# A change to a kernel

A Trainium2 kernel in raw Bass. Each change is traced through the code before it is run; then its result is given, and at the end why.

## The inputs

From the reference program:

~~~python
kernel_name = 'mk_metaformer_d4_conv_nchw256_r4_406051'
~~~

The reference program's inputs, by name, type and shape:

~~~text
x: float32 [8, 64, 16, 16]
L0_conv_Wq: float32 [64, 64]
L0_conv_bq: float32 [64]
L0_conv_Wk: float32 [64, 64]
L0_conv_bk: float32 [64]
L0_conv_Wv: float32 [128, 64]
L0_conv_bv: float32 [128]
L0_conv_Wf: float32 [64, 64]
L0_conv_bf: float32 [64]
L0_conv_bn_gamma: float32 [64]
L0_conv_bn_beta: float32 [64]
L0_conv_bn_mean: float32 [64]
L0_conv_bn_var: float32 [64]
L0_ffn_router_w: float32 [8, 64]
L0_ffn_w1: float32 [8, 64, 64]
L0_ffn_b1: float32 [8, 64]
L0_ffn_w2: float32 [8, 64, 64]
L0_ffn_b2: float32 [8, 64]
L1_conv_qkv_w: float32 [192, 64]
L1_conv_qkv_b: float32 [192]
L1_conv_fc_w: float32 [4, 4]
L1_conv_fc_b: float32 [4]
L1_conv_ln_g: float32 [16]
L1_conv_ln_b: float32 [16]
L1_conv_proj_w: float32 [64, 64]
L1_conv_proj_b: float32 [64]
L1_ffn_gate_w: float32 [64, 16]
L1_ffn_gate_b: float32 [16]
L1_ffn_w1: float32 [16, 64, 128]
L1_ffn_w2: float32 [16, 64, 128]
L1_ffn_w3: float32 [16, 128, 64]
L2_conv_phi_w: float32 [24, 256]
L2_conv_phi_b: float32 [24]
L2_conv_rms_w: float32 [256]
L2_conv_alpha_pre: float32 [1]
L2_conv_alpha_post: float32 [1]
L2_conv_alpha_res: float32 [1]
L2_conv_conv_w: float32 [64, 64, 3, 3]
L2_conv_conv_b: float32 [64]
L2_ffn_router_w: float32 [8, 64]
L2_ffn_w1: float32 [8, 64, 64]
L2_ffn_b1: float32 [8, 64]
L2_ffn_w2: float32 [8, 64, 64]
L2_ffn_b2: float32 [8, 64]
L3_conv_codebook: float32 [256, 64]
L3_ffn_gate_w: float32 [64, 8]
L3_ffn_gate_b: float32 [8]
L3_ffn_W1: float32 [8, 64, 128]
L3_ffn_b1: float32 [8, 128]
L3_ffn_W2: float32 [8, 128, 64]
L3_ffn_b2: float32 [8, 64]
~~~

## The kernel

This version passes the check below. Parts that the changes do not touch are left out, as marked.

~~~python
import concourse.bass as bass
from concourse import mybir
from contextlib import ExitStack
B, C, H, W = 8, 64, 16, 16
P = 128
NT = B * H * W // P
HALF = NT // 2
NPIX = H * W
DILS = (1, 2, 4, 8)
PADX = 8
CODES = 256
EPS_C, EPS_T = 1e-6, 1e-5
MOE = [dict(E=8, D2=64, act="gelu", skip=True, norm=True, swiglu=False),
       dict(E=16, D2=128, act="silu", skip=False, norm=True, swiglu=True),
       dict(E=8, D2=64, act="gelu", skip=True, norm=True, swiglu=False),
       dict(E=8, D2=128, act="gelu", skip=False, norm=False, swiglu=False)]
# ... lines 17 to 36 left out
WSCALE = 64.0
CSCALE = 16.0
SPREAD = [0, 2]
# ... lines 40 to 43 left out
SPLIT_COLS = 512
# ... lines 45 to 52 left out
    at, where = 0, {}
# ... lines 54 to 57 left out
def metaformer(nc: bass.Bass, dram, codebook, out):
    fp32, fp16, i32, u32 = mybir.dt.float32, mybir.dt.float16, mybir.dt.int32, mybir.dt.uint32
# ... lines 60 to 63 left out
    with ctx:
# ... lines 65 to 68 left out
        packs, K = {}, {}
# ... lines 70 to 81 left out
        packs["half"] = sb("pack_half", [P, width], fp16)[:, :]
        for name, (at, rows, cols) in where.items():
            K[name] = packs["half"][0:rows, at:at + cols]
        at, _, cols = where["sel0"]
        K["sel0_rows"] = packs["half"][0:P, at:at + cols]
        WH, WL = {}, {}
        for _, name in SPLIT + [("", "mix"), ("", "projs")]:
# ... lines 89 to 91 left out
        res = sb("res", [P, NT, C])
        base = sb("base", [P, NT, C])
        xn = sb("xn", [P, NT, C])
        xt = sb("xt", [P, NT, 2, C], fp16)
        xs = sb("xs", [P, NT * P], fp16)
        bst = sb("bst", [P, NT, 6])
        mean = sb("mean", [P, NT])
        gap = sb("gap", [P, NT])
        veps = sb("veps", [P, 64])
        rstd = sb("rstd", [P, 64])
        seed = sb("seed", [P, 64], i32)
# ... lines 103 to 128 left out
        stk = q1
# ... lines 130 to 132 left out
        fx = sb("fx", [P, NT, C])
# ... lines 134 to 165 left out
        HIGH_LAG, LAG, PLAIN_LAG = 2, 5, 3
# ... lines 167 to 174 left out
        bank = [ctx.enter_context(nc.psum_tensor(f"bank{i}", [P, 512], fp32)) for i in range(8)]
        loaded = {pk: sem("loaded_" + pk) for pk in packs}
        S = {n: sem(n) for n in (
            "vec_step src_ready high_ready low_ready halves_T chan_act chan_vec weight_scaled weight_high weight_low_pool weight_low_vec "
            "consts_set qkv_out qkv_in sq_ready qk_normed q_T q_chan kv_out kv_sq "
            "norm_begun kvn_out heads_ready gate_out gmax_ready gexp_ready gated wf_in wf_out "
            "logits_out sub_ready exp_ready comb_ready comb_T comb_act comb_vec b2_ready "
            "h_out act_out cb_out weighted out_added routed b2_both acc_copied acc_T skip_added unit_high unit_low_vec unit_low_pool second_out acc_in "
# ... lines 183 to 187 left out
        chunks = 4
        SPL = ["ln0", "ln1", "ln2", "stk", "fln", "ln3", "ln4", "ln5", "ln6", "ln7"]
        TRN = [x for x in SPL if x != "ln4"]
# ... lines 191 to 194 left out
        def added_before(m):
            return chunks * sum(units[a] for a in DIRECT if a < m)
# ... lines 197 to 201 left out
        AFTER_MOE = ("ln2", "ln4", "ln6")
# ... lines 203 to 214 left out
        def _(sp):
# ... lines 216 to 223 left out
        def _(pool):
# ... lines 225 to 231 left out
            def weight_lows(names):
                for name in names:
# ... lines 234 to 236 left out
                    for at in range(0, cols, SPLIT_COLS):
                        part = slice(at, min(at + SPLIT_COLS, cols))
# ... lines 239 to 280 left out
            nc.gpsimd.tensor_tensor(base[:, :, :], base[:, :, :], fx[:, :, :], ALU.add).then_inc(S["conv_added"], 1)
# ... lines 282 to 289 left out
        def _(act):
            for pk in ("c0", "half", "c1", "m0", "l1", "m2", "w2"):
                act.dma_start(packs[pk], dram[pk]).then_inc(loaded[pk], 16)
            def high(name, c, src=xn):
                act.wait_ge(S["src_ready"], chunks * SPL.index(name) + c + 1)
                nc.scalar.activation(xt[:, 4 * c:4 * c + 4, 0, :], src[:, 4 * c:4 * c + 4, :], ACT.Copy)\
                    .then_inc(S["high_ready"], 1)
            def split(name, between=None):
                src = {"stk": stk, "fln": fx}.get(name, xn)
                for c in range(2 if name in AFTER_MOE else 0, chunks):
                    high(name, c, src)
                if between:
                    between()
                if name in TRN:
# ... lines 304 to 309 stand in the diff
                if done >= 2:
                    act.wait_ge(S["acc_T"], done - 1)
                nc.scalar.activation(acc_out[:, c % 2, :], bank[6 + c % 2][:, 0:256], ACT.Copy)\
                    .then_inc(S["acc_copied"], 1)
# ... lines 314 to 316 left out
            def moe(m):
                cfg = MOE[m]
                E = cfg["E"]
                for h in range(2):
                    act.wait_ge(S["sub_ready"], 2 * m + h + 1)
                    t = slice(HALF * h, HALF * h + HALF)
                    nc.scalar.activation(rp[:, t, 0:E], rl[:, t, 0:E], ACT.Exp).then_inc(S["exp_ready"], 1)
                load_table(ACT.Silu if cfg["swiglu"] else ACT.Gelu)
                if m in SPREAD:
                    act.wait_ge(S["comb_T"], 2 * SPREAD.index(m) + 1)
                    nc.scalar.activation(cT[0:2 * E, 0:1024], bank[4][0:2 * E, :].bitcast(fp16), ACT.Copy)\
                        .then_inc(S["comb_act"], 1)
                N = chunks * units[m]
                if m == 3:
                    for k in range(N):
# ... lines 332 to 335 left out
                        for dst, done in ((g, "act_out"), (gh, "unit_high")):
                            nc.scalar.activation(dst[:, n % DEPTH, :], bank[k % 4][:, :], ACT.Gelu,
                                                 bias=K["b1_3"][:, k % units[m]:k % units[m] + 1],
                                                 scale=1 / WSCALE).then_inc(S[done], 1)
# ... lines 340 to 459 left out
        def _(dve):
            V = nc.vector
            steps = [0]
            def seq(ins):
                steps[0] += 1
                ins.then_inc(S["vec_step"], 1)
                dve.wait_ge(S["vec_step"], steps[0])
            def bc(ap, n):
                return ap.unsqueeze(len(ap.shape)).broadcast_to(list(ap.shape) + [n])
            def row(ap, n):
                return ap.unsqueeze(1).broadcast_to([ap.shape[0], n] + list(ap.shape[1:]))
            def rsqrt(dst, src, n):
                bits = seed[:, 0:n]
                seq(V.tensor_scalar(bits, src.bitcast(i32), 1, None, ALU.arith_shift_right))
                seq(V.tensor_scalar(dst.bitcast(i32), bits, -1.0, float(0x5F1FFFF9), ALU.mult, ALU.add))
                tmp, part = bits.bitcast(fp32), step_part[:, 0:n]
                seq(V.scalar_tensor_tensor(tmp, dst, -0.703952253, dst, ALU.mult, ALU.mult))
                seq(V.tensor_tensor(tmp, tmp, src, ALU.mult))
                seq(V.scalar_tensor_tensor(dst, tmp, 1.68191391, dst, ALU.add, ALU.mult))
                V.scalar_tensor_tensor(tmp, dst, -1.0, dst, ALU.mult, ALU.mult)
                seq(V.tensor_scalar_mul(part, dst, 3.0 / 8))
                seq(V.tensor_tensor(tmp, tmp, src, ALU.mult))
                seq(V.scalar_tensor_tensor(tmp, tmp, 10.0 / 3, tmp, ALU.add, ALU.mult))
                seq(V.scalar_tensor_tensor(dst, tmp, 5.0, part, ALU.add, ALU.mult))
            def low(name, c, src=xn):
                t = slice(4 * c, 4 * c + 4)
# ... lines 486 to 576 stand in the diff
                dve.wait_ge(S["vec_step"], steps[0] - 1)
            def routing(m):
                cfg = MOE[m]
                E = cfg["E"]
                rank = row(K["rank8" if E == 8 else "rank16"], HALF)
# ... lines 582 to 595 stand in the diff
                    dve.wait_ge(S["vec_step"], steps[0] - 1 + h)
                    V.tensor_tensor(L, L, bc(d[0], E), ALU.subtract).then_inc(S["sub_ready"], 1)
                for h, (L, _, Kk, _, _) in enumerate(A):
                    dve.wait_ge(S["sub_ready"], 2 * m + h + 1)
                    alternate(V.scalar_tensor_tensor(Kk, L, 0.0, rank, ALU.is_equal, ALU.mult))
                for (_, _, Kk, _, _), d in zip(A, D):
# ... lines 602 to 658 left out
            def moe(m):
                cfg = MOE[m]
                routing(m)
                U = units[m]
                N = chunks * U
# ... lines 664 to 670 left out
            def turned_units(m):
                U, N = units[m], chunks * units[m]
                def residual(c):
                    done = SPREAD.index(m) * chunks + c
# ... lines 675 to 680 left out
                def add_skip(c):
                    t = slice(4 * c, 4 * c + 4)
                    V.tensor_tensor(res[:, t, :], res[:, t, :], xn[:, t, :], ALU.add).then_inc(S["skip_added"], 1)
                for k in range(N):
# ... lines 685 to 708 left out
                    if k == 8:
                        dve.wait_ge(S["acc_in"], SPREAD.index(m) * chunks + 1)
                        for step in range(4):
                            early_norm(step)
                    if k == 12:
                        dve.wait_ge(S["acc_in"], SPREAD.index(m) * chunks + 2)
                        for step in range(4, 8):
                            early_norm(step)
                    if k > 12:
                        for step in range(3 * k - 31, 3 * k - 28):
                            early_norm(step)
# ... lines 720 to 730 stand in the diff
                dve.wait_ge(S["second_out"], first_unit[m] + j + 1)
                if j >= 1:
                    dve.wait_ge(S["out_added"], added_before(m) + j)
                for t in range(4):
                    x = 4 * c + t
                    last = V.scalar_tensor_tensor(res[:, x, :], bank[4 + j % 4][:, 64 * t:64 * t + 64],
                                                  rp[:, x, e:e + 1], res[:, x, :], ALU.mult, ALU.add)
                last.then_inc(S["out_added"], 1)
            def gated_units(m):
                U, N, n0 = units[m], chunks * units[m], first_unit[m]
                for k in range(N + LAG + 1):
                    if k < N:
                        dve.wait_ge(S["act_out"], n0 + k + 1)
# ... lines 744 to 751 stand in the diff
                        early_norm(k - LAG - U)
                    if LAG + 2 * U <= k < LAG + 2 * U + 20:
                        if k == LAG + 2 * U:
                            dve.wait_ge(S["out_added"], added_before(m) + 2 * U)
                        early_norm(k - LAG - 2 * U + 4)
                    if k == LAG + 2 * U + 24:
                        dve.wait_ge(S["src_ready"], chunks * SPL.index(f"ln{2 * m + 2}") + 2)
                        low(f"ln{2 * m + 2}", 0)
# ... lines 760 to 765 stand in the diff
                    if k < N and not low_on_pool(m, k):
                        n = n0 + k
                        dve.wait_ge(S["unit_high"], added_before(m) + k + 1)
                        V.tensor_tensor(gl[:, n % DEPTH, :], g[:, n % DEPTH, :], gh[:, n % DEPTH, :],
                                        ALU.subtract).then_inc(S["unit_low_vec"], 1)
# ... lines 771 to 781 left out
                seq(V.tensor_scalar_mul(projs[:, :], K["projw"], K["lng"]))
# ... lines 783 to 792 left out
            def phi_sums():
                dve.wait_ge(loaded["l2"], 16)
                seq(V.tensor_tensor(phig[:, :, :], K["phi"].rearrange("p (k n) -> p k n", n=4), row(K["rms"], 24),
# ... lines 796 to 802 stand in the diff
                    V.scalar_tensor_tensor(WL[name], K[name], WSCALE, WH[name], ALU.mult, ALU.subtract)\
                        .then_inc(S["weight_low_vec"], 1)
            dve.wait_ge(loaded["c0"], 16)
            for n in range(8):
                dve.wait_ge(S["qkv_out"], n + 1)
                V.scalar_tensor_tensor(qkv[:, 2 * n:2 * n + 2, :],
                                       bank[n % 4][:, :].rearrange("p (t c) -> p t c", c=256), 1 / WSCALE,
                                       row(K["bqkv"], 2), ALU.mult, ALU.add).then_inc(S["qkv_in"], 1)
# ... lines 811 to 866 left out
            xR = K["xR"].rearrange("p (t c) -> p t c", c=C)
            for j in range(2):
                t = slice(8 * j, 8 * j + 8)
                dve.wait_ge(S["wf_out"], j + 1)
# ... lines 871 to 884 stand in the diff
                src = bank[n % 4][:, 0:384].rearrange("p (t c) -> p t c", c=192)
                V.scalar_tensor_tensor(q1[:, t, :], src[:, :, 0:64], 1 / WSCALE, row(K["qkvb"][:, 0:64], 2),
                                       ALU.mult, ALU.add)
                V.scalar_tensor_tensor(kvx[:, 1, PADX + 2 * n:PADX + 2 * n + 2, :, :].rearrange("p t a c -> p t (a c)"),
                                       src[:, :, 64:192], 1 / WSCALE, row(K["qkvb"][:, 64:192], 2), ALU.mult, ALU.add)\
                    .then_inc(S["kv1_in"], 1)
            dve.wait_ge(S["kv1_in"], 8)
            dve.wait_ge(S["pb_out"], 1)
            V.tensor_tensor(pbias[:, :], bank[4][:, 0:64], K["projb"], ALU.add).then_inc(S["pbias_in"], 1)
            dve.wait_ge(S["pads_set"], 8)
            for n, (r, i) in enumerate(LOGIT_ORDER):
                if r != 1:
                    dve.wait_ge(S["shift_in"], 2 * (SHIFTS.index((i, r)) + 1))
# ... lines 898 to 928 left out
            for i in range(4):
# ... lines 930 to 945 left out
                if i == 0:
                    part = tops_mem[:, :].rearrange("p (i s g) -> p i s g", i=4, s=3)
# ... lines 948 to 961 left out
            for c in range(chunks):
                x = slice(4 * c, 4 * c + 4)
                V.tensor_tensor(s3[:, 3, x, :, :], s3[:, 3, x, :, :], bc(total[:, 3, x, :], 8), ALU.mult)\
                    .then_inc(S["src_ready"], 1)
            dve.wait_ge(S["src_ready"], chunks * SPL.index("stk") + chunks)
# ... lines 967 to 989 left out
            for c in range(chunks):
                q = slice(16 * c, 16 * c + 16)
                V.tensor_tensor(f3[:, q, :], f3[:, q, :], bc(rstd[:, q], 16), ALU.mult).then_inc(S["src_ready"], 1)
            dve.wait_ge(S["src_ready"], chunks * SPL.index("fln") + chunks)
            split("fln")
            dve.wait_ge(S["proj_out"], 1)
            for h in range(2):
                t = slice(8 * h, 8 * h + 8)
# ... lines 998 to 1006 stand in the diff
            seq(V.tensor_scalar_mul(pooled[:, :], bank[6][:, P:P + 64], 1.0 / NPIX))
            seq(V.tensor_tensor(cbs[:, :], pooled[:, :], pooled[:, :], ALU.mult))
            seq(V.tensor_reduce(sc[:, 0:1], cbs[:, :], AX, ALU.add))
            seq(V.tensor_scalar(sc[:, 0:1], sc[:, 0:1], 1.0 / 64, 1e-20, ALU.mult, ALU.add))
            rsqrt(sc[:, 1:2], sc[:, 0:1], 1)
            dve.wait_ge(S["norm_out"], 1)
            seq(V.tensor_scalar_mul(code_norm[:, 0, :], bank[1][0:1, 0:CODES], WSCALE ** -2))
            V.scalar_tensor_tensor(code_norm[:, 1, :], bank[1][0:1, 0:CODES], WSCALE ** -2, code_norm[:, 0, :],
                                   ALU.mult, ALU.subtract).then_inc(S["norm_set"], 1)
# ... lines 1016 to 1021 left out
            for step in range(40):
# ... lines 1023 to 1036 left out
                seq(total)
                seq(V.reciprocal(rs4[:, :], rs4[:, :]))
                seq(V.tensor_tensor(v, v, bc(rs4[:, :], 4), ALU.mult))
            seq(V.tensor_reduce(sc[:, 4:5], hx[:, 8:24:5], AX, ALU.add))
# ... lines 1041 to 1049 stand in the diff
                for x in (2 * n, 2 * n + 1):
                    dve.wait_ge(S["nd_ready"], x + 1)
                    V.max(mx8[:, x, :], nd[:, x, :]).then_inc(S["max_ready"], 1)
                for x in (2 * n, 2 * n + 1):
                    dve.wait_ge(S["max_ready"], x + 1)
                    V.max_index(ix8[:, x, :], mx8[:, x, :], nd[:, x, :]).then_inc(S["idx_ready"], 1)
            for c in range(chunks):
                t = slice(4 * c, 4 * c + 4)
                dve.wait_ge(S[f"gathered{c}"], 16 * 4)
# ... lines 1059 to 1069 stand in the diff
            T = nc.tensor
            ident = K["ident"]
            def transposed(name):
                for j in range(2):
                    if name in AFTER_MOE:
                        pe.wait_ge(S["acc_in"], chunks * SPREAD.index(AFTER_MOE.index(name)) + 3 + j)
# ... lines 1076 to 1087 stand in the diff
            def keep_warm(n, unused=7):
                for _ in range(n):
                    T.matmul(bank[unused][:, :], xs[:, 0:P], xs[:, 0:512], start=True, stop=True)
            def warm_for_norm(s, n):
                pe.wait_ge(S["norm_begun"], s + 1)
                keep_warm(n, unused=2)
            def split_weights(name):
                if name in POOL_LOWS:
                    pe.wait_ge(S["weight_low_pool"], POOL_LOWS.index(name) + 1)
                else:
                    pe.wait_ge(S["weight_low_vec"], VEC_LOWS.index(name) + 1)
            def moe(m):
                cfg = MOE[m]
                E, U = cfg["E"], units[m]
                sel = K["sel3" if m == 3 else "sel0"]
                N = chunks * U
# ... lines 1104 to 1106 left out
                def first(k):
                    n, c, un = n0 + k, k // U, k % U
                    hb = 2 if cfg["swiglu"] else 4
                    if k >= hb:
                        if m == 3:
                            pe.wait_ge(S["unit_high"], added_before(3) + k - hb + 1)
# ... lines 1113 to 1118 left out
                    for name, dst in names:
                        T.matmul(dst[:, :], WH[name][:, P * un:P * un + P], x, start=True, stop=False)
                        mm = T.matmul(dst[:, :], WL[name][:, P * un:P * un + P], x, start=False, stop=True)
                    mm.then_inc(S["h_out"], 1)
# ... lines 1123 to 1128 left out
                def second(k):
# ... lines 1130 to 1138 left out
                    for part, a in ((gh, 0), (gl, 1)):
# ... lines 1140 to 1142 left out
                        for t in range(4):
                            for b, w in ((0, WH), (1, WL)):
                                mm = T.matmul(out_bank[:, 64 * t:64 * t + 64],
# ... lines 1146 to 1150 left out
                    mm.then_inc(S["second_out"], 1)
                def tile_pairs(ap):
                    return ap.rearrange("p (u h k) -> p h u k", h=2, k=P)
                def turned_second(k):
                    n, c, un = n0 + k, k // U, k % U
                    acc = bank[6 + c % 2]
                    if un == 0:
                        if SPREAD.index(m) * chunks + c >= 2:
                            pe.wait_ge(S["acc_in"], SPREAD.index(m) * chunks + c - 1)
# ... lines 1160 to 1165 left out
                    for h in range(2):
                        mm = T.matmul(acc[64 * h:64 * h + 64, 0:256], K[f"w2_{m}"][:, 64 * un:64 * un + 64],
                                      tile_pairs(gw[:, n % DEPTH, :])[:, h], start=False, stop=(un == U - 1),
                                      skip_group_check=True)
                    mm.then_inc(S["second_out"], 1)
                def turn_back(c):
                    done = SPREAD.index(m) * chunks + c
                    pe.wait_ge(S["acc_copied"], done + 1)
                    for u in range(2):
# ... lines 1175 to 1189 stand in the diff
                if m in SPREAD:
                    for j in range(2):
                        pe.wait_ge(S["comb_ready"], 2 * SPREAD.index(m) + j + 1)
                        for x in range(8):
                            mm = T.transpose(bank[4 + j][0:2 * E, :].bitcast(fp16)[:, P * x:P * x + P],
                                             c2[:, 8 * j + x, 0:2 * E], K["identh"])
                        mm.then_inc(S["comb_T"], 1)
                    keep_warm(6)
                    pe.wait_ge(S["comb_act"], SPREAD.index(m) + 1)
                    pe.wait_ge(S["comb_vec"], SPREAD.index(m) + 1)
                    pe.wait_ge(S["b2_ready"], SPREAD.index(m) + 1)
# ... lines 1201 to 1224 left out
                for k in range(N + LAG):
                    if early_units <= k + ahead < N:
                        first(k + ahead)
                    if k >= LAG:
                        second(k - LAG)
            pe.wait_ge(loaded["half"], 16)
# ... lines 1231 to 1239 stand in the diff
                    mm = project(bank[n % 4][:, 256 * e:256 * e + 256], 2 * n + e, "wqkv")
                mm.then_inc(S["qkv_out"], 1)
            keep_warm(22, unused=5)
            for j in range(4):
                if j % 2 == 0:
                    pe.wait_ge(S["qk_normed"], j // 2 + 1)
                for e in range(2):
                    for h in range(2):
                        tt = 2 * (2 * j + e) + h
                        mm = T.matmul(bank[4][64 * h:64 * h + 64, P * j:P * j + P], qkv[:, tt, 64:128],
                                      qkv[:, tt, 128:256], start=(j == 0 and e == 0), stop=(j == 3 and e == 1),
                                      skip_group_check=True)
            mm.then_inc(S["kv_out"], 1)
            for i in range(HALF):
# ... lines 1254 to 1259 left out
                mm = T.transpose(bank[6 + i // 4][:, P * (i % 4):P * (i % 4) + P],
                                 q1[:, 2 * i:2 * i + 2, :], ident)
                if i % 4 == 3:
                    mm.then_inc(S["q_T"], 1)
            pe.wait_ge(S["q_chan"], 2)
            keep_warm(14, unused=7)
            for n, (bd, b0) in enumerate(((bdg, 2), (bdc, 0))):
                pe.wait_ge(S["heads_ready"], n + 1)
                for j in range(4):
                    mm = T.matmul(bank[b0 + j // 2][:, 256 * (j % 2):256 * (j % 2) + 256], bd[:, j, :, :].rearrange("p a c -> p (a c)"),
                                  qC[:, 2 * j:2 * j + 2, :], start=True, stop=True)
                mm.then_inc(S["gate_out"], 1)
# ... lines 1272 to 1274 left out
            for j in range(2):
                for x in range(8):
                    for h in range(2):
                        q = slice(64 * h, 64 * h + 64)
                        mm = T.matmul(bank[j][q, 64 * x:64 * x + 64],
                                      qkg[q, :, :].rearrange("p j (y x) -> p (j y) x", x=W)[:, :, 8 * j + x],
                                      wfs[q, :], start=True, stop=True, skip_group_check=True)
                mm.then_inc(S["wf_out"], 1)
            warm_for_norm(1, 20)
            transposed("ln1")
            moe(0)
# ... lines 1286 to 1301 stand in the diff
            for n, (i, r) in enumerate(SHIFTS):
                if n >= 4:
                    pe.wait_ge(S["shift_in"], 2 * (n - 3))
                at = P * (2 * i + r // 2)
                T.matmul(bank[4 + n % 4][:, :], K["shift"][:, at:at + P],
# ... lines 1307 to 1311 left out
            for c in range(8):
                mm = T.matmul(bank[0][:, 0:384], ident, products[:, :, :, c], start=(c == 0), stop=(c == 7))
            mm.then_inc(S["logit_summed"], 1)
            for m in range(9):
                pe.wait_ge(S["value_product"], m + 1)
                for s in range(3):
                    mm = T.matmul(bank[2 + m // 3][:, 0:256], ident, slots[m % 6][:, 256 * s:256 * s + 256],
                                  start=(m % 3 == 0 and s == 0), stop=(m % 3 == 2 and s == 2))
                mm.then_inc(S["tap_row_summed"], 1)
            for name, weight, done in (("stk", "mix", "mix_out"), ("fln", "projs", "proj_out")):
                if name == "stk":
                    keep_warm(8, unused=5)
                else:
# ... lines 1325 to 1332 stand in the diff
            transposed("ln3")
            moe(1)
            warm_for_norm(4, 14)
            pe.wait_ge(S["low_ready"], chunks * SPL.index("ln4") + chunks)
# ... lines 1337 to 1359 left out
            for x in range(NT):
                pe.wait_ge(S["stack_act"], x + 1)
                for x0, x1 in ((max(x - 1, 0), min(x + 2, 8)), (max(x - 1, 8), min(x + 2, NT))):
                    if x0 >= x1:
                        continue
                    dst = bank[x0 // 8][:, 64 * (x0 % 8):64 * (x0 % 8) + 64 * (x1 - x0)]
                    for r in range(3):
                        for w in (WH, WL):
                            taps = w["convw"][:, 192 * r + 64 * (x0 - x + 1):192 * r + 64 * (x1 - x + 1)]
                            mm = T.matmul(dst, stack[:, r, x, :], taps, start=False, stop=(x == NT - 1),
                                          skip_group_check=True)
                if x in (8, NT - 1):
                    mm.then_inc(S["conv_out"], 1)
            warm_for_norm(5, 18)
            transposed("ln5")
# ... lines 1375 to 1384 stand in the diff
                    dst = bank[n % 4][:, 256 * (x % 2):256 * (x % 2) + 256]
                    for a in range(2):
                        T.matmul(dst, minus[:, :], code_norm[:, a, :], start=(a == 0), stop=False)
                    for w in (WH, WL):
                        mm = T.matmul(dst, xs[:, P * x:P * x + P], w["cbT"], start=False, stop=(w is WL))
                mm.then_inc(S["dot_out"], 1)
# ... lines 1391 to 1393 left out
def kernel(**inputs):
# ... lines 1395 to 1410 left out
    for name, src in (("bf", "bf"), ("bng", "bn_gamma"), ("bnb", "bn_beta"), ("bnm", "bn_mean"), ("bnv", "bn_var")):
# ... lines 1412 to 1438 left out
    parts["lnb"] = np.broadcast_to(np.tile(v["L1_conv_ln_b"], 8)[:, None], (P, P))
# ... lines 1440 to 1454 left out
    for name, E, per, size in (("sel0", 8, 2, 1.0), ("sel3", 8, 1, 1.0)):
# ... lines 1456 to 1460 left out
        for name, (at, rows, cols) in where.items():
# ... lines 1462 to 1477 left out
~~~

## The check

Each version is built for the chip and then run in the instruction-level simulator with its race detector on. The run must end, and the outputs must be finite and agree with the reference within bounds. A version can fail by a data race, a semaphore race, a deadlock, NaN or inf, wrong values, a read of memory that it has not written, or a refusal by the build. The simulator fills memory that was never written with NaN and refuses most reads of bytes that still belong to an earlier tile.

## Change 1, to the kernel above

~~~diff
--- before.py
+++ after.py
@@ -304,6 +304,9 @@
                     act.wait_ge(S["halves_T"], 2 * TRN.index(name) + 1)
                     nc.scalar.activation(xs[:, 0:1024], bank[6][:, :].bitcast(fp16), ACT.Copy)\
                         .then_inc(S["chan_act"], 1)
+                    act.wait_ge(S["halves_T"], 2 * TRN.index(name) + 2)
+                    nc.scalar.activation(xs[:, 1536:2048], bank[4][:, 0:256].bitcast(fp16), ACT.Copy)\
+                        .then_inc(S["chan_act"], 1)
             def copy_out(m, c):
                 done = SPREAD.index(m) * chunks + c
                 act.wait_ge(S["second_out"], first_unit[m] + units[m] * (c + 1))
@@ -486,91 +489,123 @@
                 dve.wait_ge(S["high_ready"], chunks * SPL.index(name) + c + 1)
                 V.tensor_tensor(xt[:, t, 1, :], src[:, t, :], xt[:, t, 0, :], ALU.subtract)\
                     .then_inc(S["low_ready"], 1)
+            def channels_in(name):
+                dve.wait_ge(S["halves_T"], 2 * TRN.index(name) + 2)
+                V.tensor_copy(xs[:, 1024:1536], bank[7][:, 0:256].bitcast(fp16)).then_inc(S["chan_vec"], 1)
             def split(name):
-                src = {"stk": stk, "fln": fx}.get(name, xn)
-                for c in range(2 if name in AFTER_MOE else 0, chunks):
-                    low(name, c, src)
-                if name in TRN:
-                    dve.wait_ge(S["halves_T"], 2 * TRN.index(name) + 2)
-                    V.tensor_copy(xs[:, 1024:2048], bank[7][:, :].bitcast(fp16)).then_inc(S["chan_vec"], 1)
-            def stats(src, x0, x1, eps, signal=False):
+                for c in range(chunks):
+                    low(name, c, {"stk": stk, "fln": fx}[name])
+                channels_in(name)
+            def done(ins):
+                steps[0] += 1
+                ins.then_inc(S["vec_step"], 1)
+            def stats(src, x0, x1, signal=False):
                 for x in range(x0, x1):
                     last = V.bn_stats(bst[:, x, :], src[:, x, :])
                     if x == x0 and signal:
                         last.then_inc(S["norm_begun"], 1)
-                seq(last)
-                st, t = bst[:, x0:x1, :], slice(x0, x1)
-                V.tensor_tensor(mean[:, t], st[:, :, 1], st[:, :, 4], ALU.add)
-                V.tensor_tensor(gap[:, t], st[:, :, 1], st[:, :, 4], ALU.subtract)
-                seq(V.tensor_tensor(veps[:, t], st[:, :, 2], st[:, :, 5], ALU.add))
-                V.tensor_scalar_mul(mean[:, t], mean[:, t], 0.5)
-                V.scalar_tensor_tensor(gap[:, t], gap[:, t], 0.25, gap[:, t], ALU.mult, ALU.mult)
-                seq(V.tensor_scalar(veps[:, t], veps[:, t], 1.0 / C, eps, ALU.mult, ALU.add))
-                seq(V.tensor_tensor(veps[:, t], veps[:, t], gap[:, t], ALU.add))
-            def normed(src, x0, x1):
-                seq(V.tensor_tensor(xn[:, x0:x1, :], src[:, x0:x1, :], bc(mean[:, x0:x1], C), ALU.subtract))
-                for x in range(x0, x1, 4):
-                    V.tensor_tensor(xn[:, x:x + 4, :], xn[:, x:x + 4, :], bc(rstd[:, x:x + 4], C), ALU.mult)\
-                        .then_inc(S["src_ready"], 1)
-            def early_norm(step):
-                dve.wait_ge(S["vec_step"], steps[0])
-                t = slice(0, HALF)
+                done(last)
+            def norm_factor(x0, x1, k, eps):
+                t = slice(x0, x1)
                 a, b = bst[:, t, :], veps[:, t]
                 y, tmp, part = rstd[:, t], seed[:, t].bitcast(fp32), step_part[:, t]
-                if step < 8:
-                    last = V.bn_stats(bst[:, step, :], res[:, step, :])
-                elif step == 8:
+                if k == 0:
                     V.tensor_tensor(mean[:, t], a[:, :, 1], a[:, :, 4], ALU.add)
                     V.tensor_tensor(gap[:, t], a[:, :, 1], a[:, :, 4], ALU.subtract)
-                    last = V.tensor_tensor(b, a[:, :, 2], a[:, :, 5], ALU.add)
-                elif step == 9:
+                    done(V.tensor_tensor(b, a[:, :, 2], a[:, :, 5], ALU.add))
+                elif k == 1:
                     V.tensor_scalar_mul(mean[:, t], mean[:, t], 0.5)
                     V.scalar_tensor_tensor(gap[:, t], gap[:, t], 0.25, gap[:, t], ALU.mult, ALU.mult)
-                    last = V.tensor_scalar(b, b, 1.0 / C, EPS_C, ALU.mult, ALU.add)
-                elif step == 10:
-                    last = V.tensor_tensor(b, b, gap[:, t], ALU.add)
-                elif step == 11:
-                    last = V.tensor_scalar(seed[:, t], b.bitcast(i32), 1, None, ALU.arith_shift_right)
-                elif step == 12:
-                    last = V.tensor_scalar(y.bitcast(i32), seed[:, t], -1.0, float(0x5F1FFFF9), ALU.mult, ALU.add)
-                elif step == 13:
-                    last = V.scalar_tensor_tensor(tmp, y, -0.703952253, y, ALU.mult, ALU.mult)
-                elif step == 14:
-                    last = V.tensor_tensor(tmp, tmp, b, ALU.mult)
-                elif step == 15:
-                    last = V.scalar_tensor_tensor(y, tmp, 1.68191391, y, ALU.add, ALU.mult)
-                elif step == 16:
+                    done(V.tensor_scalar(b, b, 1.0 / C, eps, ALU.mult, ALU.add))
+                elif k == 2:
+                    done(V.tensor_tensor(b, b, gap[:, t], ALU.add))
+                elif k == 3:
+                    done(V.tensor_scalar(seed[:, t], b.bitcast(i32), 1, None, ALU.arith_shift_right))
+                elif k == 4:
+                    done(V.tensor_scalar(y.bitcast(i32), seed[:, t], -1.0, float(0x5F1FFFF9), ALU.mult, ALU.add))
+                elif k == 5:
+                    done(V.scalar_tensor_tensor(tmp, y, -0.703952253, y, ALU.mult, ALU.mult))
+                elif k == 6:
+                    done(V.tensor_tensor(tmp, tmp, b, ALU.mult))
+                elif k == 7:
+                    done(V.scalar_tensor_tensor(y, tmp, 1.68191391, y, ALU.add, ALU.mult))
+                elif k == 8:
                     V.scalar_tensor_tensor(tmp, y, -1.0, y, ALU.mult, ALU.mult)
-                    last = V.tensor_scalar_mul(part, y, 3.0 / 8)
-                elif step == 17:
-                    last = V.tensor_tensor(tmp, tmp, b, ALU.mult)
-                elif step == 18:
-                    last = V.scalar_tensor_tensor(tmp, tmp, 10.0 / 3, tmp, ALU.add, ALU.mult)
-                elif step == 19:
-                    last = V.scalar_tensor_tensor(y, tmp, 5.0, part, ALU.add, ALU.mult)
-                elif step < 22:
-                    x = slice(4 * (step - 20), 4 * (step - 20) + 4)
-                    last = V.tensor_tensor(xn[:, x, :], res[:, x, :], bc(mean[:, x], C), ALU.subtract)
+                    done(V.tensor_scalar_mul(part, y, 3.0 / 8))
+                elif k == 9:
+                    done(V.tensor_tensor(tmp, tmp, b, ALU.mult))
+                elif k == 10:
+                    done(V.scalar_tensor_tensor(tmp, tmp, 10.0 / 3, tmp, ALU.add, ALU.mult))
                 else:
-                    x = slice(4 * (step - 22), 4 * (step - 22) + 4)
-                    V.tensor_tensor(xn[:, x, :], xn[:, x, :], bc(rstd[:, x], C), ALU.mult).then_inc(S["src_ready"], 1)
-                    return
-                steps[0] += 1
-                last.then_inc(S["vec_step"], 1)
+                    done(V.scalar_tensor_tensor(y, tmp, 5.0, part, ALU.add, ALU.mult))
+            def norm_tile(src, x):
+                ins = V.tensor_scalar(xn[:, x, :], src[:, x, :], mean[:, x:x + 1], rstd[:, x:x + 1],
+                                      ALU.subtract, ALU.mult)
+                if x % 4 == 3:
+                    ins.then_inc(S["src_ready"], 1)
+            def norm_in_halves(name, src, eps):
+                stats(src, 0, HALF, signal=True)
+                for k in range(12):
+                    if k < HALF:
+                        ins = V.bn_stats(bst[:, HALF + k, :], src[:, HALF + k, :])
+                        if k == HALF - 1:
+                            done(ins)
+                            dve.wait_ge(S["vec_step"], steps[0] - 1)
+                        else:
+                            dve.wait_ge(S["vec_step"], steps[0])
+                    else:
+                        dve.wait_ge(S["vec_step"], steps[0] - 1)
+                        norm_factor(HALF, NT, k - HALF, eps)
+                        dve.wait_ge(S["vec_step"], steps[0] - 1)
+                    norm_factor(0, HALF, k, eps)
+                dve.wait_ge(S["vec_step"], steps[0])
+                for x in range(HALF):
+                    norm_tile(src, x)
+                    dve.wait_ge(S["vec_step"], steps[0])
+                    norm_factor(HALF, NT, 4 + x, eps)
+                dve.wait_ge(S["vec_step"], steps[0])
+                for x in range(HALF, HALF + 4):
+                    norm_tile(src, x)
+                low(name, 0)
+                for x in range(HALF + 4, NT):
+                    norm_tile(src, x)
+                for c in range(1, chunks):
+                    low(name, c)
+                channels_in(name)
+            def early_norm(step, x0=0, x1=HALF):
+                n = x1 - x0
+                dve.wait_ge(S["vec_step"], steps[0])
+                if step < n:
+                    done(V.bn_stats(bst[:, x0 + step, :], res[:, x0 + step, :]))
+                elif step < n + 12:
+                    norm_factor(x0, x1, step - n, EPS_C)
+                else:
+                    x = x0 + 2 * (step - n - 12)
+                    norm_tile(res, x)
+                    norm_tile(res, x + 1)
             def code_distance(h):
                 t = slice(8 * h, 8 * h + 8)
                 dve.wait_ge(S["z_squared"], h + 1)
                 seq(V.tensor_reduce(zz[:, t], fq[:, t, :], AX, ALU.add))
                 V.tensor_scalar_mul(zz[:, t], zz[:, t], -1.0).then_inc(S["zz_ready"], 1)
-            def ln(s, src, eps):
-                x0 = 8 if f"ln{s}" in AFTER_MOE else 0
-                stats(src, x0, NT, eps, signal=True)
-                rsqrt(rstd[:, x0:NT], veps[:, x0:NT], NT - x0)
-                normed(src, x0, NT)
-                dve.wait_ge(S["src_ready"], chunks * SPL.index(f"ln{s}") + chunks)
-                if s == 6:
-                    code_distance(0)
-                split(f"ln{s}")
+            def ln_tail(s, x0):
+                name = f"ln{s}"
+                for k in range(12):
+                    dve.wait_ge(S["vec_step"], steps[0])
+                    norm_factor(x0, NT, k, EPS_C)
+                    if s == 4 and k == 3:
+                        low(name, 2)
+                    if s != 4 and k in (2, 5):
+                        low(name, k // 3)
+                    if s == 6 and k == 8:
+                        code_distance(0)
+                dve.wait_ge(S["vec_step"], steps[0])
+                for x in range(x0, NT):
+                    norm_tile(res, x)
+                for c in range(x0 // 4, chunks):
+                    low(name, c)
+                if name in TRN:
+                    channels_in(name)
             def alternate(ins):
                 steps[0] += 1
                 ins.then_inc(S["vec_step"], 1)
@@ -582,14 +617,14 @@
                 halves = (slice(0, HALF), slice(HALF, NT))
                 A = [[a[:, t, 0:E] for a in (rl, rp, rk, o1, o2)] for t in halves]
                 D = [[a[:, t] for a in rm] for t in halves]
-                dve.wait_ge(S["logits_out"], m + 1)
-                logits = bank[5][:, 0:NT * E].rearrange("p (t e) -> p t e", e=E)
-                for (L, _, _, _, _), t in zip(A, halves):
+                for h, (L, _, _, _, _) in enumerate(A):
+                    dve.wait_ge(S["logits_out"], 2 * m + h + 1)
+                    logits = bank[5 + h][:, 0:HALF * E].rearrange("p (t e) -> p t e", e=E)
                     if f"gb{m}" in K:
-                        alternate(V.scalar_tensor_tensor(L, logits[:, t, :], 1 / WSCALE, row(K[f"gb{m}"], HALF),
+                        alternate(V.scalar_tensor_tensor(L, logits, 1 / WSCALE, row(K[f"gb{m}"], HALF),
                                                          ALU.mult, ALU.add))
                     else:
-                        alternate(V.tensor_scalar_mul(L, logits[:, t, :], 1 / WSCALE))
+                        alternate(V.tensor_scalar_mul(L, logits, 1 / WSCALE))
                 for (L, _, _, _, _), d in zip(A, D):
                     alternate(V.tensor_reduce(d[0], L, AX, ALU.max))
                 for h, ((L, _, _, _, _), d) in enumerate(zip(A, D)):
@@ -720,11 +755,11 @@
                 for step in range(17, 24):
                     early_norm(step)
                 residual(2)
-                dve.wait_ge(S["src_ready"], chunks * SPL.index(f"ln{2 * m + 2}") + 2)
-                low(f"ln{2 * m + 2}", 0)
-                low(f"ln{2 * m + 2}", 1)
+                dve.wait_ge(S["acc_in"], SPREAD.index(m) * chunks + 3)
+                stats(res, 8, 12)
                 residual(3)
                 dve.wait_ge(S["acc_in"], (SPREAD.index(m) + 1) * chunks)
+                stats(res, 12, NT, signal=True)
             def add_output(m, j):
                 U = units[m]
                 c, e = j // U, j % U
@@ -744,8 +779,16 @@
                         V.scalar_tensor_tensor(gw[:, (n0 + k) % DEPTH, :], g[:, (n0 + k) % DEPTH, :], CSCALE / WSCALE,
                                                bank[2 + k % 2][:, :], ALU.mult, ALU.mult).then_inc(S["weighted"], 1)
                     j = k - LAG
+                    if k == LAG + 3 * U:
+                        dve.wait_ge(S["out_added"], added_before(m) + 3 * U)
+                    if N <= k <= N + 3:
+                        early_norm(2 * (k - N) + N - LAG - 3 * U, 8, 12)
                     if 0 <= j < N:
                         add_output(m, j)
+                    if LAG + 3 * U <= k < N:
+                        early_norm(k - LAG - 3 * U, 8, 12)
+                    if N <= k <= N + 2:
+                        early_norm(2 * (k - N) + N - LAG - 3 * U + 1, 8, 12)
                     if LAG + U <= k < LAG + U + 4:
                         if k == LAG + U:
                             dve.wait_ge(S["out_added"], added_before(m) + U)
@@ -760,6 +803,7 @@
                     if k == LAG + 2 * U + 26:
                         low(f"ln{2 * m + 2}", 1)
                 dve.wait_ge(S["out_added"], added_before(m) + N)
+                stats(res, 12, NT, signal=True)
             def plain_units(m):
                 N, n0 = chunks * units[m], first_unit[m]
                 for k in range(N + PLAIN_LAG):
@@ -796,7 +840,7 @@
                                     ALU.mult))
                 V.tensor_reduce(phis[:, :], phig[:, :, :], AX, ALU.add).then_inc(S["phis_ready"], 1)
             dve.wait_ge(loaded["x"], 16)
-            ln(0, K["xT"].rearrange("p (t c) -> p t c", c=C), EPS_C)
+            norm_in_halves("ln0", K["xT"].rearrange("p (t c) -> p t c", c=C), EPS_C)
             def weight_lows(names):
                 for name in names:
                     dve.wait_ge(S["weight_high"], HIGHS.index(name) + 1)
@@ -871,14 +915,10 @@
                 seq(V.tensor_tensor(xn[:, t, :], bank[j][:, :].rearrange("p (t c) -> p t c", c=C),
                                     row(bfs[:, :], 8), ALU.add))
                 seq(V.scalar_tensor_tensor(res[:, t, :], xn[:, t, :], 0.0, xR[:, t, :], ALU.max, ALU.add))
-                stats(res, 8 * j, 8 * j + 8, EPS_T, signal=(j == 1))
-            rsqrt(rstd[:, 0:NT], veps[:, 0:NT], NT)
-            normed(res, 0, NT)
+            norm_in_halves("ln1", res, EPS_T)
             dve.wait_ge(loaded["r"], 16)
-            dve.wait_ge(S["src_ready"], chunks * SPL.index("ln1") + chunks)
-            split("ln1")
             moe(0)
-            ln(2, res, EPS_C)
+            ln_tail(2, 8)
             for n in range(8):
                 t = slice(2 * n, 2 * n + 2)
                 dve.wait_ge(S["kv1_out"], n + 1)
@@ -998,9 +1038,9 @@
                 last = V.scalar_tensor_tensor(res[:, t, :], bank[h][:, :].rearrange("p (x c) -> p x c", c=C),
                                               1 / WSCALE, base[:, t, :], ALU.mult, ALU.add)
             seq(last)
-            ln(3, res, EPS_T)
+            norm_in_halves("ln3", res, EPS_T)
             moe(1)
-            ln(4, res, EPS_C)
+            ln_tail(4, 12)
             V.tensor_reduce(xsum[:, :], xn[:, :, :].rearrange("p x c -> p c x"), AX, ALU.add).then_inc(S["xsum_ready"], 1)
             dve.wait_ge(S["pool_out"], 1)
             V.tensor_scalar_mul(pooledT[:, :], bank[6][0:64, 0:P], 1.0 / NPIX).then_inc(S["poolT_in"], 1)
@@ -1041,9 +1081,9 @@
             seq(V.tensor_scalar_mul(sc[:, 4:5], sc[:, 4:5], 0.25))
             dve.wait_ge(S["conv_added"], 1)
             seq(V.scalar_tensor_tensor(res[:, :, :], xn[:, :, :], sc[:, 4:5], base[:, :, :], ALU.mult, ALU.add))
-            ln(5, res, EPS_T)
+            norm_in_halves("ln5", res, EPS_T)
             moe(2)
-            ln(6, res, EPS_C)
+            ln_tail(6, 8)
             for n in range(HALF):
                 if n == 1:
                     code_distance(1)
@@ -1059,11 +1099,19 @@
                 seq(V.tensor_tensor(zq[:, t, :], zq[:, t, :], xn[:, t, :], ALU.subtract))
                 seq(V.tensor_tensor(zq[:, t, :], zq[:, t, :], xn[:, t, :], ALU.add))
                 seq(V.tensor_tensor(res[:, t, :], res[:, t, :], zq[:, t, :], ALU.add))
-                stats(res, 4 * c, 4 * c + 4, EPS_T, signal=(c == 3))
-            rsqrt(rstd[:, 0:NT], veps[:, 0:NT], NT)
-            normed(res, 0, NT)
-            dve.wait_ge(S["src_ready"], chunks * SPL.index("ln7") + chunks)
-            split("ln7")
+                stats(res, 4 * c, 4 * c + 4, signal=(c == 3))
+                if c == 0:
+                    continue
+                x0 = 0 if c == 1 else 4 * c
+                for k in range(12):
+                    dve.wait_ge(S["vec_step"], steps[0])
+                    norm_factor(x0, 4 * c + 4, k, EPS_T)
+                dve.wait_ge(S["vec_step"], steps[0])
+                for x in range(x0, 4 * c + 4):
+                    norm_tile(res, x)
+                for part in range(x0 // 4, c + 1):
+                    low("ln7", part)
+            channels_in("ln7")
             moe(3)
         @block.tensor
         def _(pe):
@@ -1076,12 +1124,13 @@
                     for x in range(8):
                         if x % 4 == 0:
                             pe.wait_ge(S["low_ready"], chunks * SPL.index(name) + 2 * j + x // 4 + 1)
-                        mm = T.transpose(bank[6 + j][:, :].bitcast(fp16)[:, P * x:P * x + P],
-                                         xt[:, 8 * j + x, :, :].rearrange("p a c -> p (a c)"), K["identh"])
+                        dst, at = (bank[4], P * (x - 4)) if (j, x // 4) == (1, 1) else (bank[6 + j], P * x)
+                        mm = T.transpose(dst[:, :].bitcast(fp16)[:, at:at + P], xt[:, 8 * j + x, :, :].rearrange("p a c -> p (a c)"), K["identh"])
                     mm.then_inc(S["halves_T"], 1)
-            def chan_ready(name):
-                pe.wait_ge(S["chan_act"], TRN.index(name) + 1)
-                pe.wait_ge(S["chan_vec"], TRN.index(name) + 1)
+            def chan_ready(name, half):
+                pe.wait_ge(S["chan_act"], 2 * TRN.index(name) + half + 1)
+                if half == 1:
+                    pe.wait_ge(S["chan_vec"], TRN.index(name) + 1)
             def project(dst, x, name):
                 T.matmul(dst, xs[:, P * x:P * x + P], WH[name], start=True, stop=False)
                 return T.matmul(dst, xs[:, P * x:P * x + P], WL[name], start=False, stop=True)
@@ -1175,15 +1224,16 @@
                         mm = T.transpose(bank[6 + c % 2][:, 256 + P * u:256 + P * u + P],
                                          acc_out[:, c % 2, P * u:P * u + P], ident)
                     mm.then_inc(S["acc_T"], 1)
-                chan_ready(f"ln{2 * m + 1}")
                 if m in DIRECT:
                     split_weights(f"w2_{m}")
                 else:
                     split_weights(f"w1_{m}")
                     pe.wait_ge(loaded["w2"], 16)
-                for x in range(NT):
-                    mm = project(bank[5][:, E * x:E * x + E], x, f"rw{m}")
-                mm.then_inc(S["logits_out"], 1)
+                for h in range(2):
+                    chan_ready(f"ln{2 * m + 1}", h)
+                    for x in range(HALF):
+                        mm = project(bank[5 + h][:, E * x:E * x + E], HALF * h + x, f"rw{m}")
+                    mm.then_inc(S["logits_out"], 1)
                 for k in range(early_units):
                     first(k)
                 keep_warm(12)
@@ -1231,9 +1281,10 @@
             for _ in range(16):
                 T.matmul(bank[2][:, 0:3 * P], K["identh"], K["rowshift"], start=True, stop=True)
             transposed("ln0")
-            chan_ready("ln0")
             split_weights("wqkv")
             for n in range(8):
+                if n % 4 == 0:
+                    chan_ready("ln0", n // 4)
                 if n >= 4:
                     pe.wait_ge(S["qkv_in"], n - 3)
                 for e in range(2):
@@ -1286,16 +1337,17 @@
             warm_for_norm(2, 14)
             transposed("ln2")
             pe.wait_ge(S["mix_set"], 2)
-            T.matmul(bank[4][:, 0:64], K["lnb"][0:64, :], K["projw"][0:64, :], start=True, stop=True)\
-                .then_inc(S["pb_out"], 1)
-            chan_ready("ln2")
             split_weights("qkvw")
             for n in range(8):
+                if n % 4 == 0:
+                    chan_ready("ln2", n // 4)
                 if n >= 4:
                     pe.wait_ge(S["kv1_in"], n - 3)
                 for e in range(2):
                     mm = project(bank[n % 4][:, 192 * e:192 * e + 192], 2 * n + e, "qkvw")
                 mm.then_inc(S["kv1_out"], 1)
+            T.matmul(bank[4][:, 0:64], K["lnb"][0:64, :], K["projw"][0:64, :], start=True, stop=True)\
+                .then_inc(S["pb_out"], 1)
             keep_warm(8, unused=5)
             pe.wait_ge(S["kv1_in"], 8)
             pe.wait_ge(S["pbias_in"], 1)
@@ -1325,8 +1377,9 @@
                     pe.wait_ge(S["fsq_ready"], 1)
                     keep_warm(12, unused=2)
                 transposed(name)
-                chan_ready(name)
                 for x in range(NT):
+                    if x % 8 == 0:
+                        chan_ready(name, x // 8)
                     mm = project(bank[x // 8][:, 64 * (x % 8):64 * (x % 8) + 64], x, weight)
                 mm.then_inc(S[done], 1)
             warm_for_norm(3, 20)
@@ -1375,10 +1428,11 @@
             moe(2)
             warm_for_norm(6, 14)
             transposed("ln6")
-            chan_ready("ln6")
             split_weights("cbT")
             pe.wait_ge(S["consts_set"], 3)
             for n in range(8):
+                if n % 4 == 0:
+                    chan_ready("ln6", n // 4)
                 if n >= 4:
                     pe.wait_ge(S["nd_ready"], 2 * (n - 3))
                 for x in (2 * n, 2 * n + 1):
~~~

### Trace

1. Hunks in order.
   - ACT `split`: adds a second wait on `halves_T` and a copy of `bank[4][:, 0:256]` into `xs[:, 1536:2048]`, so `chan_act` now counts two per name.
   - DVE helpers: `channels_in` copies half of bank 7. New `done`, `norm_factor`, `norm_tile`, `norm_in_halves`, `ln_tail`; `early_norm` takes a range.
   - `routing`: `logits_out` counts two per layer, in banks 5 and 6.
   - `turned_units`: statistics of tiles 8..15 join the residuals; `low` of chunks 0 and 1 leaves.
   - `gated_units`: `early_norm(…, 8, 12)` and final statistics.
   - ln0, ln1, ln3, ln5 use `norm_in_halves`; ln2, ln4, ln6 use `ln_tail`; ln7 is normalised by chunk.
   - PE: `transposed` sends the last four tiles to bank 4; `chan_ready` takes a half; logits, qkv, qkvw, mix, projs and cbT wait by half; the `pb_out` matmul moves later.

2. Channel copies. For j=1, x=0..3 go to bank 7 at fp16 columns 0..511, and x=4..7 go to bank 4 at `P * (x - 4)`, again 0..511. `bank[7][:, 0:256].bitcast(fp16)` is 512 elements for `xs[:, 1024:1536]`, and bank 4 gives 512 for `xs[:, 1536:2048]`. Both copies follow `halves_T` 2i+2. PE's half 0 reads `xs[:, 0:1024]` after `chan_act` 2i+1; half 1 needs 2i+2 and `chan_vec` i+1. The regions are disjoint and the counts agree.

3. Does bank 4 still belong to another user?
   - ln0: kv writes bank 4 only after `chan_ready("ln0", 1)` at n=4.
   - ln2: the `pb_out` matmul now sits after the n=4 wait, so ACT has read bank 4. DVE takes `pb_out` after its kv1 loop, and PE waits for `kv1_in` 8 only after issuing that matmul, so there is no cycle. Shift n=0 overwrites bank 4 after `pbias_in`.
   - After the SPREAD layers: `comb_act` released bank 4 and `acc_in` covers DVE's last work.
   - stk: bank 4 carried tap rows. The `low_ready` of chunk 3 follows the whole stack, to which those sums contribute. Their reader is left out.

4. Logits in bank 6: h=1 is written after `chan_ready(…, 1)`, so ACT's read of bank 6 is over. DVE reads bank 5 after 2m+1 and bank 6 after 2m+2, so it never reads the bank PE is filling. Later writers: turned accumulators follow `comb_ready`, which routing gives after both logits reads. `second` for layers 1 and 3 cycles through banks 4..7; bank 5 comes before bank 6 in PE order, and bank 5 already needed the routing reads finished. The guard itself is left out. `keep_warm(12)` writes bank 7, which `chan_vec` has released.

5. `norm_in_halves`, with s the count after the first `done`.
   - k=0 waits for s, A0 gives s+1. k=1 waits for s+1.
   - k=7: A6 gave s+7, tile 15's statistics give s+8, the wait is s+7, and A7 gives s+9.
   - k=8 waits for s+8 (statistics), B0 gives s+10, waits for s+9 (A7), A8 gives s+11.
   - k=9 waits for s+10 (B0), B1 gives s+12, waits for s+11 (A8).
   - k=11: B3 gives s+16, A11 gives s+17, then a full wait.
   - x=0..7 interleaves B4..B11, each after a full wait, then one more wait before tiles 8..15.

   Every dependent pair has its wait. The Trainium skill says same-engine program order does not make a read after a write safe on VectorE, and here semaphores supply the order. Within k=0, 1 and 8 the unsignalled instructions do not read one another. `mean`, `rstd`, `seed` and `step_part` slices are disjoint for A and B.

6. `norm_tile` takes two fp32 `[P, 1]` pointer scalars, which share a dtype as the Trainium skill requires. `src_ready` rises at tiles 3, 7, 11 and 15, four per name. `low` waits for `high_ready`, which ACT gives after that count, so `xn` is complete.

7. `gated_units`, taking U=16, N=64, LAG=5 (E·D2/128; the `units` line is left out). At k=53 `out_added` +48 covers chunk 2. Steps 0..10 run at k=53..63; k=64 does 11 and 12, k=65 13 and 14, k=66 15 and 16, k=67 17. The total is 4+12+2=18 steps, in order. The first-half sequence (k=37..56 gives 4..23) overlaps at k=53..56 on disjoint slices, each beginning with a full wait. `low` of ln4: 0 at k=61, 1 at k=63, 2 in `ln_tail` at k=3, 3 at the end.

8. `turned_units`: the first-half total is 8+12+4=24, matching steps 0..23 (k=13 gives 8..10, k=15 gives 14..16, then 17..23). `stats(res, 8, 12)` follows `acc_in` +3 and the last statistics follow +4. `norm_begun` rises once per norm, so `warm_for_norm(s)` still sees s+1. `ln_tail` calls `low(name, 0)` at k=2 and `low(name, 1)` at k=5 because `k // 3` is 0 and 1.

9. ln7: c=1 normalises tiles 0..7, after chunks 0 and 1 have used `xn` in the `zq` lines. c=2 and c=3 write only their own chunk. Factors start after a full wait, and `low` 0..3 is issued once each.

10. Is `done` shadowed? `residual` assigns its own local `done` and does not call the helper in the printed part. The ACT and PE uses of the name are in other functions.

11. Can `code_distance(0)` in `ln_tail(6, 8)` at k=8 hang? It waits for `z_squared` 1 before tiles 8..15 are normalised, whereas the old line followed all of `normed`. Half 0 needs only tiles 0..7, whose `src_ready` came from `early_norm` 21 and 23. If ACT produced it in `between`, after `high` of chunks 2 and 3, DVE and ACT would wait on each other. The producer's lines are left out; the printed lines show only half 0's data, and that is ready.

12. The printed counts, banks and waits agree everywhere. The riskiest new access is the transposes and their ACT copy in bank 4, closed by `chan_ready(…, 1)` before each later writer shown. The remaining doubt is the earlier `z_squared` wait, which would be a hang. The forecast is a pass.

Verdict before the run: it passes the check (chance of passing: 70 in 100).

### Result

The version passed the check. It also gave the right result on a Trainium2 chip.

## Why change 1 passed

A near version failed with a data race:

~~~text
PsumBankConflict: PSUM bank conflict (core 0): Activation READ(bank7) and the earlier DVE READ(bank7) both use PSUM bank 7, partitions 0-31, and nothing orders them: the earlier instruction is DVE instruction #71 and engine Activation is only synchronized with DVE instructions through #70.
Prior Instruction I-1351 : DVE TensorCopy wait:S[halves_T]>=2 out=[dt.float16@xs_set+1024:[[2048, 128], [1, 512]]] in=[dt.float16@bank7_set:[[1024, 128], [1, 512]]]  update:S[chan_vec]++1
[cut]
~~~

From that version to this one:

~~~diff
--- before.py
+++ after.py
@@ -306,5 +306,5 @@
                         .then_inc(S["chan_act"], 1)
                     act.wait_ge(S["halves_T"], 2 * TRN.index(name) + 2)
-                    nc.scalar.activation(xs[:, 1536:2048], bank[7][:, 256:512].bitcast(fp16), ACT.Copy)\
+                    nc.scalar.activation(xs[:, 1536:2048], bank[4][:, 0:256].bitcast(fp16), ACT.Copy)\
                         .then_inc(S["chan_act"], 1)
             def copy_out(m, c):
@@ -1125,6 +1125,6 @@
                         if x % 4 == 0:
                             pe.wait_ge(S["low_ready"], chunks * SPL.index(name) + 2 * j + x // 4 + 1)
-                        mm = T.transpose(bank[6 + j][:, :].bitcast(fp16)[:, P * x:P * x + P],
-                                         xt[:, 8 * j + x, :, :].rearrange("p a c -> p (a c)"), K["identh"])
+                        dst, at = (bank[4], P * (x - 4)) if (j, x // 4) == (1, 1) else (bank[6 + j], P * x)
+                        mm = T.transpose(dst[:, :].bitcast(fp16)[:, at:at + P], xt[:, 8 * j + x, :, :].rearrange("p a c -> p (a c)"), K["identh"])
                     mm.then_inc(S["halves_T"], 1)
             def chan_ready(name, half):
@@ -1338,6 +1338,4 @@
             transposed("ln2")
             pe.wait_ge(S["mix_set"], 2)
-            T.matmul(bank[4][:, 0:64], K["lnb"][0:64, :], K["projw"][0:64, :], start=True, stop=True)\
-                .then_inc(S["pb_out"], 1)
             split_weights("qkvw")
             for n in range(8):
@@ -1349,4 +1347,6 @@
                     mm = project(bank[n % 4][:, 192 * e:192 * e + 192], 2 * n + e, "qkvw")
                 mm.then_inc(S["kv1_out"], 1)
+            T.matmul(bank[4][:, 0:64], K["lnb"][0:64, :], K["projw"][0:64, :], start=True, stop=True)\
+                .then_inc(S["pb_out"], 1)
             keep_warm(8, unused=5)
             pe.wait_ge(S["kv1_in"], 8)
~~~

The easiest place to break was the new second channel copy. DVE's `channels_in` and ACT's `split` both wait for the same `halves_T` count, 2i+2, and nothing orders the two copies against each other. They must therefore use different PSUM banks. The line that ensures it is `dst, at = (bank[4], P * (x - 4)) if (j, x // 4) == (1, 1) else (bank[6 + j], P * x)`, with ACT reading `bank[4][:, 0:256]`.

The near version left all eight transposes of j=1 in bank 7, and ACT read `bank[7][:, 256:512]` while DVE read `bank[7][:, 0:256]`. The columns are disjoint, yet the message reports `Activation READ(bank7)` and the earlier `DVE READ(bank7)`, the TensorCopy I-1351, with nothing ordering them. The rule is in the message and in the PSUM page of the Trainium skill: two engines on one bank and quadrant collide, two reads at disjoint columns included.

Taking bank 4 made the old `pb_out` matmul a hazard, since it wrote bank 4 straight after `transposed("ln2")`, with only `mix_set` between. It now follows the projection loop, whose n=4 trip runs `chan_ready("ln2", 1)`, so ACT's second copy is finished.

The trace in hindsight. The forecast was right. Steps 2 and 3 decided it: they give the separate banks and the release of bank 4, including the moved `pb_out` matmul. Step 2 closes on "The regions are disjoint and the counts agree" and never states that two unordered reads of one bank collide, which is the rule the near version broke.

Step 5's counts recount correctly to s+17, and step 7's 4+12+2=18 holds for its assumed U=16.

Step 7 rested on the left-out `units` line; steps 3 (the stk reader), 4 (the bank guard) and 11 (the `z_squared` producer) rested on left-out lines. The result settles step 11's doubt for this program: the earlier wait did not hang in the simulator or on the chip.

To carry over. When a PSUM evacuation is split between ScalarE and VectorE on the same semaphore count, check that the two halves lie in different banks (or quadrants), not merely different columns, and that every later writer of the newly used bank waits for the new reader.
